# A change to a kernel

A Trainium2 kernel in raw Bass. Each change is traced through the code before it is run; then its result is given, and at the end why.

## The inputs

From the reference program:

~~~python
kernel_name = 'mk_recurrent_d1_jaxref_r8_1aa4d4'
_drawn_inputs = setup_inputs
def setup_inputs(seed: int=0):
    np.random.seed(seed)
    _w = jnp.asarray
    def _L0_attn_setup():
        import jax, jax.numpy as jnp
        import numpy as np
        DIM = 128
        DIM_HEADS = 128
        HEADS = 8
        DHEAD = DIM_HEADS // HEADS
        EPS = 1e-06
        def _l2norm(t, axis=-1):
            n = jnp.sqrt(jnp.sum(t * t, axis=axis, keepdims=True))
            return t / jnp.maximum(n, 1e-12)
        key = jax.random.key(seed)
        k1, k2, k3 = jax.random.split(key, 3)
        x = jax.random.normal(k1, (8, 512, DIM), dtype=jnp.float32)
        norm_weight = jnp.ones((DIM,), dtype=jnp.float32)
        w_qkv = jax.random.normal(k2, (3 * DIM_HEADS, DIM), dtype=jnp.float32) * (1.0 / np.sqrt(DIM))
        temperature = jnp.zeros((HEADS, 1, 1), dtype=jnp.float32)
        w_out = jax.random.normal(k3, (DIM, DIM_HEADS), dtype=jnp.float32) * (1.0 / np.sqrt(DIM_HEADS))
        return {'x': x, 'norm_weight': norm_weight, 'w_qkv': w_qkv, 'temperature': temperature, 'w_out': w_out}
    _L0_attn_in = _L0_attn_setup()
    def _L0_ffn_setup():
        import jax, jax.numpy as jnp
        import numpy as np
        B, S, D, E, F = (2, 256, 128, 8, 512)
        key = jax.random.key(seed)
        ks = jax.random.split(key, 4)
        return {'hidden_states': jax.random.normal(ks[0], (B, S, D), dtype=jnp.float32), 'Wr': jax.random.normal(ks[1], (D, E), dtype=jnp.float32) * (1.0 / np.sqrt(D)), 'W1': jax.random.normal(ks[2], (E, D, F), dtype=jnp.float32) * (1.0 / np.sqrt(D)), 'b1': jnp.zeros((E, F), dtype=jnp.float32), 'W2': jax.random.normal(ks[3], (E, F, D), dtype=jnp.float32) * (1.0 / np.sqrt(F)), 'b2': jnp.zeros((E, D), dtype=jnp.float32)}
    _L0_ffn_in = _L0_ffn_setup()
    _d = {'L0_attn_x': _L0_attn_in['x'], 'L0_attn_norm_weight': _L0_attn_in['norm_weight'], 'L0_attn_w_qkv': _L0_attn_in['w_qkv'], 'L0_attn_temperature': _L0_attn_in['temperature'], 'L0_attn_w_out': _L0_attn_in['w_out'], 'L0_ffn_Wr': _L0_ffn_in['Wr'], 'L0_ffn_W1': _L0_ffn_in['W1'], 'L0_ffn_b1': _L0_ffn_in['b1'], 'L0_ffn_W2': _L0_ffn_in['W2'], 'L0_ffn_b2': _L0_ffn_in['b2']}
    _x0 = _d['L0_attn_x']
    _d['L0_attn_x'] = jax.random.normal(jax.random.fold_in(jax.random.key(seed), 1), (2, 1024, 128), dtype=_x0.dtype)
    del _x0
    return _d
def setup_inputs(seed=0):
    import zlib
    import numpy as np
    out = dict(_drawn_inputs(seed))
    spreads = {'L0_attn_norm_weight': (1.0, 0.6),
     'L0_attn_temperature': (0.0, 2.0),
     'L0_ffn_b1': (0.0, 0.8),
     'L0_ffn_b2': (0.0, 0.8)}
    factors = {}
    for name, (base, spread) in spreads.items():
        noise = np.random.default_rng([zlib.crc32(name.encode()), seed]).standard_normal(out[name].shape)
        drawn = base * np.exp(spread * noise) if base else spread * noise
        out[name] = jnp.asarray(drawn.astype(out[name].dtype))
    for name, factor in factors.items():
        out[name] = (out[name] * factor).astype(out[name].dtype)
    return out
~~~

## The kernel

This version passes the check below. Parts that the changes do not touch are left out, as marked.

~~~python
from contextlib import ExitStack
import concourse.bass as bass
from concourse import mybir
F32 = mybir.dt.float32
BF16 = mybir.dt.bfloat16
I32 = mybir.dt.int32
ALU = mybir.AluOpType
ACT = mybir.ActivationFunctionType
AX_X = mybir.AxisListType.X
At = bass.IndirectOffsetOnAxis
P = 128
NB = 2
NJ = 16
JB = NJ // NB
T = P * NJ
E = 8
F = 512
FC = F // P
NT = T // P + E - 1
DH = 16
SHIFT = 7
WARM_UP = 5
RING = 4
XT_RING = 6
MAT_TURN = 3
SHIFTED, RSTD, RA, RB, HALF_P = P, P + 1, P + 2, P + 3, P + 4
ROW = P + 8
LN_EPS = 1e-5
RMS_EPS = 1e-6
NORM_FLOOR = 1e-12
OUTSIDE = -1e30
SLOT_CUTS = (0, 5)
SLOTS_POOL = 12
NOWHERE = 4 * T
def attention_of(turn):
    return [k for k in range(NT) if max(k + 1, MAT_TURN + k // 2) == turn]
def build(nc, x, norm_w, w_qkv, temperature, w_out, w_r, w1, b1, w2, b2, out):
    x_v = x.rearrange("b (p j) d -> b p j d", p=P)
    out_v = out.rearrange("b n d -> (b n) d")
    rows = nc.dram_tensor("token_rows", (T, ROW), F32).ap()
    rows_v = rows.rearrange("(b p j) r -> b p j r", b=NB, p=P)
    with ExitStack() as ctx:
        def sb(name, shape, dt=F32):
            return ctx.enter_context(nc.sbuf_tensor(name, shape, dt))
        def bank(name):
            return ctx.enter_context(nc.psum_tensor(name, [P, 512], F32))
        def sem(name):
            return ctx.enter_context(nc.semaphore(name))
        ident = sb("ident", [P, P])
        ones = sb("ones", [P, P])
        ones_bf = sb("ones_bf", [P, P], BF16)
        before = sb("before", [P, P], BF16)
        head_gap = sb("head_gap", [P, P])
# ... lines 54 to 61 left out
        id_j = sb("id_j", [P, NJ], BF16)
        warm_row = sb("warm_row", [P, F], BF16)
        xe = sb("xe", [P, NJ, ROW])
        wqkv = sb("wqkv", [P, 3, P])
# ... lines 66 to 73 left out
        mv = sb("mv", [P, NJ, 2])
        v12 = sb("v12", [P, 2, NJ])
        root = sb("root", [P, 2, NJ])
        shift = sb("shift", [P, 2, NJ])
        rs = sb("rs", [P, 2, NJ])
        rt = sb("rt", [P, 2, NJ])
# ... lines 80 to 113 left out
        gram = sb("gram", [P, NB, P])
# ... lines 115 to 117 left out
        ni = sb("ni", [P, NB * P + NB])
        nt_ = sb("nt_", [P, NB * P + NB])
# ... lines 120 to 132 left out
        xTs = [sb(f"xTs{i}", [P, P]) for i in range(XT_RING)]
# ... lines 134 to 139 left out
        banks = [bank(f"bank{i}") for i in range(8)]
        hT_ps, xT_ps, y_ps, s_ps = banks[4:6], banks[6:8], (banks[0], banks[3]), banks[1:3]
# ... lines 142 to 144 left out
        slots_ps = banks[6][:, 0:2 * NT].rearrange("p (g t) -> p g t", g=2)
        wT_ps = banks[7]
        gram_ps = banks[7][:, 0:NB * P].rearrange("p (b c) -> p b c", b=NB)
        gw_ps = banks[0][:, :].rearrange("p (b c) -> p b c", b=NB)
        sim_ps = banks[1][:, 0:NB * P].rearrange("p (b c) -> p b c", b=NB)
        norm_ps = banks[2][:, 0:NB * P + NB]
        b1_ps = banks[3][:, 0:FC * NT].rearrange("p (c t) -> p c t", c=FC)
        mid_ps = banks[3][:, 0:NB * P].rearrange("p (b c) -> p b c", b=NB)
        mat_ps = banks[2][:, 0:NB * P].rearrange("p (b c) -> p b c", b=NB)
        x_in = [sem(f"x_in{i}") for i in range(NJ // 4)]
        att_w_in = sem("att_w_in")
# ... lines 156 to 161 left out
        pool_step, dve_step = sem("pool_step"), sem("dve_step")
        warm_ready, ident_ready, const_ready = sem("warm_ready"), sem("ident_ready"), sem("const_ready")
        var_ready, root_ready, rs_ready = sem("var_ready"), sem("root_ready"), sem("rs_ready")
        shift_ready = sem("shift_ready")
        wmean_done, wrc_ready, ln_ready = sem("wmean_done"), sem("wrc_ready"), sem("ln_ready")
        xT_tok_done, xT_tok_ready = sem("xT_tok_done"), sem("xT_tok_ready")
# ... lines 168 to 173 left out
            sem("scalars_ready"), sem("from_ready"), sem("to_ready"), sem("tables_ready"))
        b1t_done, b1t_ready = sem("b1t_done"), sem("b1t_ready")
        wT_done, wT_ready, temp_done = sem("wT_done"), sem("wT_ready"), sem("temp_done")
        gram_done, gram_ready, gw_done, gw_ready = sem("gram_done"), sem("gram_ready"), sem("gw_done"), sem("gw_ready")
        prod_ready, norm_done, n2_ready = sem("prod_ready"), sem("norm_done"), sem("n2_ready")
        nln_ready, nroot_ready, etemp_ready = sem("nln_ready"), sem("nroot_ready"), sem("etemp_ready")
        sim_ready, prob_ready, att_ready = sem("sim_ready"), sem("prob_ready"), sem("att_ready")
        mid_done, mid_ready, mat_done, mat_ready = sem("mid_done"), sem("mid_ready"), sem("mat_done"), sem("mat_ready")
        xn_ready, xT_done, xT_ready = sem("xn_ready"), sem("xT_done"), sem("xT_ready")
        hT_done, gelu_ready = sem("hT_done"), sem("gelu_ready")
        s_done, s0_ready, s_ready = sem("s_done"), sem("s0_ready"), sem("s_ready")
        y_done, z_ready, tanh_ready = sem("y_done"), sem("z_ready"), sem("tanh_ready")
        q_done, u_done, o_ready = sem("q_done"), sem("u_done"), sem("o_ready")
        def need(eng, semaphore, value):
            if not isinstance(value, int) or value > 0:
                eng.wait_ge(semaphore, value)
        biases = b2s[:].rearrange("p e d -> p (e d)")
        w1_v = w1.rearrange("e d f -> (e d) f")
        def offsets(engine, table, most):
            return nc.values_load_multi_w_load_instructions(
                table[0:1, :], engines=[engine], min_val=0, max_val=most,
                skip_runtime_bounds_check_because="an expert is 0 to 7 by its construction")[1]
        block = ctx.enter_context(nc.Block())
        @block.sync
        def _(sp):
            for i in range(NJ // 4):
                j = i * 4 % JB
                sp.dma_start(xe[:, i * 4:(i + 1) * 4, 0:P], x_v[i * 4 // JB, :, j:j + 4, :]).then_inc(x_in[i], 16)
            sp.dma_start(wqkv[:], w_qkv.rearrange("(s o) c -> o s c", s=3)).then_inc(att_w_in, 16)
            sp.dma_start(wout[:], w_out).then_inc(att_w_in, 16)
            sp.dma_start(w2s[:].rearrange("f (e c d) -> f e c d", e=E, c=FC),
                         w2.rearrange("e (c f) d -> f e c d", c=FC)).then_inc(w2_in, 16)
            sp.dma_start(b1s[:], b1).then_inc(b1_in, 16)
            sp.dma_start(b2s[:], b2.partition_broadcast(P)).then_inc(b2_in, 16)
            sp.wait_ge(scalars_ready, 1)
            for b in range(NB):
                sp.dma_start(rows_v[b], xe[:, b * JB:(b + 1) * JB, :]).then_inc(rows_out, 16)
            sp.wait_ge(tables_ready, 1)
            row_off = offsets(mybir.EngineType.SP, e128_at, (E - 1) * P)
            for k in range(NT):
                need(sp, hT_done, k - RING + 1)
                sp.dma_start(w1r[k % RING][:], w1_v[bass.ds(row_off[k], P), :]).then_inc(w1_in[k % RING], 16)
        @block.gpsimd
        def _(pool):
            steps = [0]
            def link(ins):
                steps[0] += 1
                ins.then_inc(pool_step, 1)
                pool.wait_ge(pool_step, steps[0])
            g = nc.gpsimd
            g.memset(ones_bf[:], 1.0)
            g.memset(warm_row[:], 0.0).then_inc(warm_ready, 1)
            link(g.memset(ones[:], 1.0))
            (g.affine_select(out=ident[:], in_=ones[:], compare_op=ALU.is_equal, fill=0.0, base=0,
                                 pattern=[[-1, P]], channel_multiplier=1)).then_inc(ident_ready, 1)
            g.memset(xe[:, :, SHIFTED:ROW], 0.0)
            g.memset(chosen[:, NJ:NJ + 1, :], 0.0)
            g.affine_select(out=before[:], in_=ones[:], compare_op=ALU.is_gt, fill=0.0, base=0,
                            pattern=[[1, P]], channel_multiplier=-1)
            g.iota(slot_iota[:], [[1, P]], base=0, channel_multiplier=0, allow_small_or_imprecise_dtypes=True)
            g.iota(tile_iota[:], [[1, NT]], base=0, channel_multiplier=0, allow_small_or_imprecise_dtypes=True)
            g.iota(tile_start[:], [[P, NT]], base=0, channel_multiplier=0, allow_small_or_imprecise_dtypes=True)
            g.iota(own_e[:], [[0, 1]], base=0, channel_multiplier=1, allow_small_or_imprecise_dtypes=True)
            g.iota(rev_e[:], [[-1, E]], base=E, channel_multiplier=0, allow_small_or_imprecise_dtypes=True)
            g.iota(id_p[:], [[T // NB, NB]], base=0, channel_multiplier=JB, allow_small_or_imprecise_dtypes=True)
            g.iota(id_j[:], [[0, NB], [1, JB]], base=1, channel_multiplier=0, allow_small_or_imprecise_dtypes=True)
            link(g.memset(earlier_e[:], float(P)))
            g.affine_select(out=earlier_e[:], in_=earlier_e[:], compare_op=ALU.is_gt, fill=0.0, base=0,
                            pattern=[[1, E], [-1, E]], channel_multiplier=0)
            link(g.memset(head_gap[:], 0.0))
            gap = head_gap[:].rearrange("p (h i) -> p h i", i=DH)
            link(g.affine_select(out=gap, in_=gap, compare_op=ALU.is_ge, fill=OUTSIDE, base=0,
                                 pattern=[[-DH, E], [0, DH]], channel_multiplier=1))
            link(g.affine_select(out=gap, in_=gap, compare_op=ALU.is_ge, fill=OUTSIDE, base=DH - 1,
                                 pattern=[[DH, E], [0, DH]], channel_multiplier=-1))
            hr = head_rows[:].rearrange("p (h i) -> p h i", i=DH)
            g.affine_select(out=hr, in_=ones[0:E, :].rearrange("p (h i) -> p h i", i=DH), compare_op=ALU.is_equal,
                            fill=0.0, base=0, pattern=[[-1, E], [0, DH]], channel_multiplier=1
                            ).then_inc(const_ready, 1)
            pool.wait_ge(rs_ready, 1)
            pool.wait_ge(shift_ready, 1)
            for j in range(0, NJ, 2):
                g.tensor_scalar(xr[:, j, :], xe[:, j, 0:P], rs[:, 1, j:j + 1], shift[:, 1, j:j + 1],
                                ALU.mult, ALU.add).then_inc(xr_pool, 1)
            pool.wait_ge(ab_ready, 1)
            for j in range(SLOTS_POOL, NJ):
                g.tensor_scalar(in_slot[:, j, :], slot_iota[:], ab_i[:, 1, j:j + 1], None, ALU.is_equal
                                ).then_inc(in_slot_pool, 1)
            pool.wait_ge(rows_out, 16 * NB)
            pool.wait_ge(from_ready, 1)
            for k in range(NT):
                if k >= 2:
                    pool.wait_ge(row_in[k % 2], 16 * (k // 2))
                g.indirect_dma_start(xg[:, k, :], None, rows, At(ap=from_row[:, k:k + 1], axis=0)
                                     ).then_inc(row_in[k % 2], 16)
            pool.wait_ge(to_ready, 1)
            for k in range(NT):
                pool.wait_ge(o_ready, k + 1)
                g.indirect_dma_start(out_v, At(ap=to_row[:, k:k + 1], axis=0), xg[:, k, 0:P], None,
                                     bounds_check=T - 1, oob_is_err=False).then_inc(result_out, 16)
            pool.wait_ge(result_out, 16 * NT)
        @block.vector
        def _(dve):
            v = nc.vector
            steps = [0]
            def link(ins):
                steps[0] += 1
                ins.then_inc(dve_step, 1)
                dve.wait_ge(dve_step, steps[0])
            def mark(ins):
                steps[0] += 1
                ins.then_inc(dve_step, 1)
                return steps[0]
            def after(count):
                dve.wait_ge(dve_step, count)
            for j in range(NJ):
                if j % 4 == 0:
                    dve.wait_ge(x_in[j // 4], 16)
                if j == 2:
                    dve.wait_ge(wmean_done, 1)
                    v.scalar_tensor_tensor(out=wrc[:], in0=wmean_ps, scalar=-1.0 / P, in1=wr[:],
                                           op0=ALU.mult, op1=ALU.add).then_inc(wrc_ready, 1)
                last = v.bn_stats(stats[:, j, :], xe[:, j, 0:P])
            link(last)
            for j in range(NJ):
                last = v.bn_aggr(mv[:, j, :], stats[:, j, :])
            link(last)
            var = mv[:, :, 1]
            v.tensor_scalar(v12[:, 0, :], var, LN_EPS, None, ALU.add)
            v.tensor_scalar(v12[:, 1, :], var, 1.0 + RMS_EPS, RMS_EPS * LN_EPS, ALU.mult, ALU.add
                            ).then_inc(var_ready, 1)
            dve.wait_ge(const_ready, 1)
            dve.wait_ge(logits_done, 1)
            rev = rev_e[:].unsqueeze(1).to_broadcast([P, NJ, E])
            max_at = mark(v.tensor_reduce(lmax[:], logits_ps, AX_X, ALU.max))
            dve.wait_ge(var_ready, 1)
            dve.wait_ge(root_ready, 1)
            root_at = mark(v.tensor_tensor(rt[:], root[:], root[:], ALU.mult))
            after(max_at)
            max_at = mark(v.tensor_tensor(is_max[:], logits_ps, lmax[:].unsqueeze(2).to_broadcast([P, NJ, E]),
                                          ALU.is_equal))
            after(root_at)
            root_at = mark(v.tensor_tensor(rt[:], rt[:], v12[:], ALU.mult))
            after(max_at)
            max_at = mark(v.tensor_tensor(is_max[:], is_max[:], rev, ALU.mult))
            after(root_at)
            root_at = mark(v.tensor_scalar(rt[:], rt[:], -0.5, 1.5, ALU.mult, ALU.add))
            after(max_at)
            max_at = mark(v.tensor_reduce(best[:], is_max[:], AX_X, ALU.max))
            after(root_at)
            v.tensor_tensor(rs[:], root[:], rt[:], ALU.mult).then_inc(rs_ready, 1)
            after(max_at)
            v.tensor_tensor(chosen[:, 0:NJ, :], rev, best[:].unsqueeze(2).to_broadcast([P, NJ, E]), ALU.is_equal
                            ).then_inc(chosen_ready, 1)
            dve.wait_ge(rs_ready, 1)
            v.scalar_tensor_tensor(out=shift[:], in0=mv[:, :, 0].unsqueeze(1).to_broadcast([P, 2, NJ]), scalar=-1.0,
                                   in1=rs[:], op0=ALU.mult, op1=ALU.mult).then_inc(shift_ready, 1)
            below_at = mark(v.tensor_tensor(below[:], logits_ps, lmax[:].unsqueeze(2).to_broadcast([P, NJ, E]),
                                            ALU.subtract))
            rfac_at = mark(v.tensor_tensor(rfac[:], rs[:, 0, :], v12[:, 0, :], ALU.mult))
            after(below_at)
            v.tensor_tensor(below[:], below[:], rs[:, 0, :].unsqueeze(2).to_broadcast([P, NJ, E]), ALU.mult
                            ).then_inc(below_ready, 1)
            after(rfac_at)
            link(v.tensor_tensor(rfac[:], rfac[:], rs[:, 1, :], ALU.mult))
            dve.wait_ge(shift_ready, 1)
            v.tensor_copy(xe[:, :, SHIFTED], shift[:, 0, :])
            v.tensor_copy(xe[:, :, RSTD], rs[:, 0, :])
            dve.wait_ge(rank_done, 1)
            dve.wait_ge(chosen_ready, 1)
            place_at = mark(v.tensor_scalar(tiles_i[:, 0, :], rank_ps[:, NJ, :], float(P - 1), None, ALU.add))
            dve.wait_ge(expo_ready, 1)
            p_at = mark(v.tensor_reduce(psum_e[:], expo[:], AX_X, ALU.add))
            after(place_at)
            place_at = mark(v.tensor_scalar(tiles_i[:, 1, :], tiles_i[:, 0, :], SHIFT, None, ALU.arith_shift_right))
            after(p_at)
            p_at = mark(v.reciprocal(p_max[:], psum_e[:]))
            after(place_at)
            place_at = mark(v.tensor_tensor(ee[:], earlier_e[:], tiles_i[:, 1, :].unsqueeze(1).to_broadcast([P, E, E]),
                                            ALU.mult))
            after(p_at)
            v.tensor_scalar(xe[:, :, HALF_P], p_max[:], 0.5, None, ALU.mult)
            after(place_at)
            place_at = mark(v.tensor_reduce(base[:], ee[:], AX_X, ALU.add))
            for b, at in enumerate((RA, RB)):
                half = slice(b * JB, (b + 1) * JB)
                last = v.scalar_tensor_tensor(out=xe[:, half, at], in0=p_max[:, half], scalar=0.5, in1=rfac[:, half],
                                              op0=ALU.mult, op1=ALU.mult)
            last.then_inc(scalars_ready, 1)
            after(place_at)
            et_at = mark(v.tensor_tensor(et[:], base[:, 1:E].unsqueeze(1).to_broadcast([P, NT, E - 1]),
                                         tile_start[:].unsqueeze(2).to_broadcast([P, NT, E - 1]), ALU.is_le))
            place_at = mark(v.tensor_tensor(place[:], rank_ps[:, 0:NJ, :], base[:].unsqueeze(1).to_broadcast([P, NJ, E]), ALU.add))
            after(et_at)
            et_at = mark(v.tensor_reduce(ef[:], et[:], AX_X, ALU.add))
            after(place_at)
            place_at = mark(v.tensor_tensor(place[:], place[:], chosen[:, 0:NJ, :], ALU.mult))
            after(et_at)
            v.tensor_scalar(e128_at[:], ef[0:1, :], float(P), None, ALU.mult)
            after(place_at)
            with nc.allow_low_precision(reason="sums of whole numbers below 2**24, and int32 holds them"):
                place_at = mark(v.tensor_reduce(pos_i[:], place[:], AX_X, ALU.add))
            v.tensor_scalar(e512_at[:], ef[0:1, :], float(F), None, ALU.mult)
            v.tensor_scalar(of_e[:], ef[0:E, :], own_e[:, 0:1], None, ALU.is_equal).then_inc(tables_ready, 1)
            after(place_at)
            v.tensor_scalar(ab_i[:, 0, :], pos_i[:], SHIFT, None, ALU.arith_shift_right)
            link(v.tensor_scalar(ab_i[:, 1, :], pos_i[:], P - 1, None, ALU.bitwise_and))
            v.tensor_copy(ab[:], ab_i[:]).then_inc(ab_ready, 1)
            dve.wait_ge(ab_ready, 1)
            v.tensor_tensor(in_tile[:], ab[:, 0, :].unsqueeze(2).to_broadcast([P, NJ, NT]),
                            tile_iota[:].unsqueeze(1).to_broadcast([P, NJ, NT]), ALU.is_equal).then_inc(in_tile_ready, 1)
            for lo, hi in zip(SLOT_CUTS, SLOT_CUTS[1:] + (SLOTS_POOL,)):
                v.tensor_tensor(in_slot[:, lo:hi, :], ab[:, 1, lo:hi].unsqueeze(2).to_broadcast([P, hi - lo, P]),
                                slot_iota[:].unsqueeze(1).to_broadcast([P, hi - lo, P]), ALU.is_equal
                                ).then_inc(in_slot_ready, 1)
                if lo == 0:
                    dve.wait_ge(in_tile_ready, 1)
                    v.tensor_tensor(tagged[:, :, 1, :], in_tile[:], id_j[:].unsqueeze(2).to_broadcast([P, NJ, NT]),
                                    ALU.mult).then_inc(tags_ready, 1)
            dve.wait_ge(slots_done, 1)
            link(v.tensor_copy(late[:], slots_ps[:, 1, :]))
            link(v.tensor_tensor(token1[:], late[:], slots_ps[:, 0, :], ALU.add))
            v.tensor_scalar(from_row[:], token1[:], -1.0, 0.0, ALU.add, ALU.max).then_inc(from_ready, 1)
            link(v.tensor_scalar(late[:], token1[:], 0.0, float(NOWHERE), ALU.is_equal, ALU.mult))
            link(v.tensor_tensor(token1[:], late[:], token1[:], ALU.add))
            v.tensor_scalar(to_row[:], token1[:], -1.0, None, ALU.add).then_inc(to_ready, 1)
            def keep_xT(k):
                dve.wait_ge(xT_done, k + 1)
                need(dve, s_done, k - XT_RING + 1)
                v.tensor_copy(xTs[k % XT_RING][:], xT_ps[k % 2][:, 0:P]).then_inc(xT_ready, 1)
            for b in range(NB):
                dve.wait_ge(gw_ready, 1)
                v.tensor_tensor(prod[:, b, :], gw[:, b, :], wqkT[:], ALU.mult).then_inc(prod_ready, 1)
            dve.wait_ge(norm_done, 1)
            v.tensor_scalar(n2[:], norm_ps, NORM_FLOOR * NORM_FLOOR, None, ALU.max).then_inc(n2_ready, 1)
            dve.wait_ge(n2_ready, 1)
            dve.wait_ge(nroot_ready, 1)
            link(v.tensor_tensor(nt_[:], ni[:], ni[:], ALU.mult))
            link(v.tensor_tensor(nt_[:], nt_[:], n2[:], ALU.mult))
            link(v.tensor_scalar(nt_[:], nt_[:], -0.5, 1.5, ALU.mult, ALU.add))
            link(v.tensor_tensor(ni[:], ni[:], nt_[:], ALU.mult))
            dve.wait_ge(etemp_ready, 1)
            link(v.tensor_scalar(qscale[:], ni[:, NB * P:], etemp[:, 0:1], None, ALU.mult))
            keep_xT(0)
            for b in range(NB):
                last = v.scalar_tensor_tensor(out=sim[:, b, :], in0=sim_ps[:, b, :], scalar=qscale[:, b:b + 1],
                                              in1=ni[:, b * P:(b + 1) * P], op0=ALU.mult, op1=ALU.mult)
            link(last)
            link(v.tensor_tensor(sim[:], sim[:], head_gap[:].unsqueeze(1).to_broadcast([P, NB, P]), ALU.add))
            link(v.tensor_reduce(smax[:], sim[:], AX_X, ALU.max))
            v.tensor_scalar(smax[:], smax[:], -1.0, None, ALU.mult).then_inc(sim_ready, 1)
            keep_xT(1)
            dve.wait_ge(prob_ready, 1)
            link(v.reciprocal(pinv[:], psumA[:]))
            for b in range(NB):
                last = v.tensor_scalar(att[:, b, :], prob[:, b, :], pinv[:, b:b + 1], None, ALU.mult)
            last.then_inc(att_ready, 1)
            def attention(k):
                dve.wait_ge(s0_ready, k + 1)
                row = xg[:, bass.ds(k, 1), :].rearrange("p a r -> p (a r)")
                acc = sg[:, bass.ds(k, 1), :].rearrange("p a r -> p (a r)")
                v.scalar_tensor_tensor(out=acc, in0=s_ps[k % 2][:, P:2 * P], scalar=row[:, RB:RB + 1], in1=acc,
                                       op0=ALU.mult, op1=ALU.add).then_inc(s_ready, 1)
            def ffn_out(k, odd):
                dve.wait_ge(y_done, k + 1)
                v.tensor_tensor(zs[odd][:], y_ps[odd][:, 0:P], biases[:, bass.ds(b_off[k], P)], ALU.add).then_inc(z_ready, 1)
            def gate(k, odd):
                dve.wait_ge(tanh_ready, k + 1)
                need(dve, u_done, k - RING + 1)
                v.scalar_tensor_tensor(out=qs[k % RING][:], in0=th[odd][:], scalar=1.0, in1=zs[odd][:],
                                       op0=ALU.add, op1=ALU.mult).then_inc(q_done, 1)
            def times_attention(k):
                acc = sg[:, bass.ds(k, 1), :].rearrange("p a r -> p (a r)")
                dve.wait_ge(q_done, k + 1)
                dve.wait_ge(s_ready, k + 1)
                need(dve, o_ready, k)
                v.tensor_tensor(us[:], qs[k % RING][:], acc, ALU.mult).then_inc(u_done, 1)
            def add_x(k):
                row = xg[:, bass.ds(k, 1), :].rearrange("p a r -> p (a r)")
                dve.wait_ge(u_done, k + 1)
                v.tensor_tensor(row[:, 0:P], us[:], row[:, 0:P], ALU.add).then_inc(o_ready, 1)
            def turn(i, odd):
                def on(k):
                    return 0 <= k < NT
                if on(i + 2):
                    keep_xT(i + 2)
                for k in attention_of(i - 1):
                    attention(k)
                if on(i - 2):
                    gate(i - 2, odd)
                for k in attention_of(i - 1):
                    times_attention(k)
                    add_x(k)
                if on(i - 1):
                    ffn_out(i - 1, 1 - odd)
            dve.wait_ge(b2_in, 16)
# ... lines 470 to 474 left out
        def _(act):
            a = nc.scalar
            act.dma_start(wr[:], w_r).then_inc(wr_in, 16)
            act.dma_start(nw[:], norm_w.rearrange("(c a) -> c a", a=1)).then_inc(att_w_in, 16)
            act.dma_start(temp[:], temperature.rearrange("h a b -> h (a b)")).then_inc(att_w_in, 16)
            a.preload_act_table_set("natural_log_exp_and_others")
            for g4 in range(4):
                act.wait_ge(xT_tok_done, g4 + 1)
                a.activation(xT[:, g4 * F:(g4 + 1) * F], banks[g4][:], ACT.Copy).then_inc(xT_tok_ready, 1)
            act.wait_ge(var_ready, 1)
            a.activation(root[:], v12[:], ACT.Ln).then_inc(ln_ready, 1)
            act.wait_ge(ln_ready, 1)
            a.activation(root[:], root[:], ACT.Exp, scale=-0.5).then_inc(root_ready, 1)
            act.wait_ge(wT_done, 1)
            act.wait_ge(att_w_in, 64)
            a.activation(wqkT[:], wT_ps[:, 0:2 * P], ACT.Copy, scale=nw[:, 0:1])
            a.activation(woutT[:], wT_ps[:, 2 * P:3 * P], ACT.Copy).then_inc(wT_ready, 1)
            act.wait_ge(temp_done, 1)
            a.activation(etemp[:], temp_ps, ACT.Exp).then_inc(etemp_ready, 1)
            act.wait_ge(rs_ready, 1)
            act.wait_ge(shift_ready, 1)
            for j in range(1, NJ, 2):
                a.activation(xr[:, j, :], xe[:, j, 0:P], ACT.Identity, bias=shift[:, 1, j:j + 1],
                             scale=rs[:, 1, j:j + 1]).then_inc(xr_act, 1)
                if j == 3:
                    act.wait_ge(below_ready, 1)
                    a.activation(expo[:], below[:], ACT.Exp).then_inc(expo_ready, 1)
            act.wait_ge(gram_done, NB)
            a.activation(gram[:], gram_ps, ACT.Copy).then_inc(gram_ready, 1)
            act.wait_ge(in_tile_ready, 1)
            for b in range(NB):
                half = slice(b * JB, (b + 1) * JB)
                last = a.activation(tagged[:, half, 0, :], in_tile[:, half, :], ACT.Copy, scale=id_p[:, b:b + 1])
            last.then_inc(id_tags_ready, 1)
            act.wait_ge(gw_done, 1)
            a.activation(gw[:], gw_ps, ACT.Copy).then_inc(gw_ready, 1)
            act.wait_ge(b1t_done, 1)
            a.activation(b1t[:], b1_ps, ACT.Copy).then_inc(b1t_ready, 1)
            act.wait_ge(n2_ready, 1)
            a.activation(ni[:], n2[:], ACT.Ln).then_inc(nln_ready, 1)
            act.wait_ge(nln_ready, 1)
            a.activation(ni[:], ni[:], ACT.Exp, scale=-0.5).then_inc(nroot_ready, 1)
            def normalise(k, odd):
                act.wait_ge(row_in[odd], 16 * (k // 2 + 1))
                need(act, xT_done, k - 1)
                a.activation(xns[odd][:], xg[:, k, 0:P], ACT.Identity, bias=xg[:, k, SHIFTED:SHIFTED + 1],
                             scale=xg[:, k, RSTD:RSTD + 1]).then_inc(xn_ready, 1)
            def attention(k):
                act.wait_ge(s_done, k + 1)
                a.activation(sg[:, bass.ds(k, 1), :].rearrange("p a r -> p (a r)"), s_ps[k % 2][:, 0:P], ACT.Copy,
                             scale=xg[:, bass.ds(k, 1), RA:RA + 1].rearrange("p a r -> p (a r)")
                             ).then_inc(s0_ready, 1)
            def gelu(k, odd):
                act.wait_ge(hT_done, k + 1)
                need(act, y_done, k - 1)
                for c in range(FC):
                    last = a.activation(gs[odd][:, c * P:(c + 1) * P], hT_ps[odd][:, c * P:(c + 1) * P], ACT.Gelu,
                                        bias=b1t[:, c, k:k + 1])
                last.then_inc(gelu_ready, 1)
            def tanh(k, odd):
                act.wait_ge(z_ready, k + 1)
                need(act, q_done, k - 1)
                a.activation(th[odd][:], zs[odd][:], ACT.Tanh,
                             scale=xg[:, bass.ds(k, 1), HALF_P:HALF_P + 1].rearrange("p a r -> p (a r)")
                             ).then_inc(tanh_ready, 1)
            def turn(i, odd):
                def on(k):
                    return not isinstance(i, int) or 0 <= k < NT
                for k in attention_of(i - 1):
                    attention(k)
                if on(i - 2):
                    tanh(i - 2, odd)
                if on(i + 3):
                    normalise(i + 3, 1 - odd)
                if on(i):
                    gelu(i, odd)
            normalise(0, 0)
            normalise(1, 1)
            act.wait_ge(sim_ready, 1)
            for b in range(NB):
                last = a.activation(prob[:, b, :], sim[:, b, :], ACT.Exp, bias=smax[:, b:b + 1],
                                    accum_out=psumA[:, b:b + 1])
            last.then_inc(prob_ready, 1)
            a.preload_act_table_set("gelu_and_others")
            normalise(2, 0)
            act.wait_ge(mid_done, 1)
            a.activation(mid[:], mid_ps, ACT.Copy).then_inc(mid_ready, 1)
            act.wait_ge(b1t_ready, 1)
            turn(0, 0)
            act.wait_ge(mat_done, 1)
            a.activation(mat[:].rearrange("p (b c) -> p b c", b=NB), mat_ps, ACT.Copy, scale=nw[:, 0:1]
                         ).then_inc(mat_ready, 1)
            for i in range(1, NT + 2):
                turn(i, i % 2)
        @block.tensor
        def _(pe):
            t = nc.tensor
            pe.wait_ge(warm_ready, 1)
            for _ in range(WARM_UP):
                t.matmul(banks[7][:], ones_bf[:], warm_row[:], start=True, stop=True)
            pe.wait_ge(ident_ready, 1)
            def transposes(g4):
                pe.wait_ge(x_in[g4], 16)
                for j in range(g4 * 4, g4 * 4 + 4):
                    last = t.transpose(banks[g4][:, (j % 4) * P:(j % 4 + 1) * P], xe[:, j, 0:P], ident[:])
                last.then_inc(xT_tok_done, 1)
            def logits(g4):
                pe.wait_ge(xT_tok_ready, g4 + 1)
                for j in range(g4 * 4, g4 * 4 + 4):
                    last = t.matmul(logits_ps[:, j, :], xT[:, j * P:(j + 1) * P], wrc[:], start=True, stop=True)
                if g4 == 3:
                    last.then_inc(logits_done, 1)
            transposes(0)
            pe.wait_ge(wr_in, 16)
            t.matmul(wmean_ps, ones[:], wr[:], start=True, stop=True).then_inc(wmean_done, 1)
            transposes(1)
            transposes(2)
# ... lines 592 to 598 left out
            t.transpose(wT_ps[:, 2 * P:3 * P], wout[:], ident[:]).then_inc(wT_done, 1)
            pe.wait_ge(const_ready, 1)
            t.matmul(temp_ps, head_rows[:], temp[:], start=True, stop=True).then_inc(temp_done, 1)
            def grams(b):
                for j in range(b * JB, (b + 1) * JB):
                    pe.wait_ge(xr_act if j % 2 else xr_pool, j // 2 + 1)
                    last = t.matmul(gram_ps[:, b, :], xr[:, j, :], xr[:, j, :],
                                    start=(j == b * JB), stop=(j == (b + 1) * JB - 1))
                last.then_inc(gram_done, 1)
            pe.wait_ge(chosen_ready, 1)
            t.matmul(rank_ps, before[:], chosen[:], start=True, stop=False, skip_group_check=True)
            for c in range(1, NJ + 1):
                last = t.matmul(rank_ps[:, c:, :], ones_bf[:], chosen[:, 0:NJ + 1 - c, :], start=False,
                                stop=(c == NJ), skip_group_check=True)
            last.then_inc(rank_done, 1)
            pe.wait_ge(wT_ready, 1)
            grams(0)
            grams(1)
            pe.wait_ge(etemp_ready, 1)
# ... lines 618 to 625 left out
            last.then_inc(slots_done, 1)
            pe.wait_ge(gram_ready, 1)
            for b in range(NB):
                last = t.matmul(gw_ps[:, b, :], gram[:, b, :], wqkT[:], start=True, stop=True)
            last.then_inc(gw_done, 1)
            pe.wait_ge(b1_in, 16)
            pe.wait_ge(tables_ready, 1)
            for c in range(FC):
                last = t.matmul(b1_ps[:, c, :], b1s[:, c * P:(c + 1) * P], of_e[:], start=True, stop=True)
            last.then_inc(b1t_done, 1)
            pe.wait_ge(gw_ready, 1)
            for b in range(NB):
                t.matmul(sim_ps[:, b, :], wqkT[:, 0:P], gw[:, b, P:2 * P], start=True, stop=True)
            for b in range(NB):
                pe.wait_ge(prod_ready, b + 1)
                t.matmul(norm_ps[:, b * P:(b + 1) * P], ones[:], prod[:, b, P:2 * P], start=True, stop=True)
                last = t.matmul(norm_ps[:, NB * P + b:NB * P + b + 1], prod[:, b, 0:P], ones[:, 0:1],
                                start=True, stop=True)
            last.then_inc(norm_done, 1)
            def middle():
                pe.wait_ge(att_ready, 1)
                for b in range(NB):
                    last = t.matmul(mid_ps[:, b, :], att[:, b, :], woutT[:], start=True, stop=True)
                last.then_inc(mid_done, 1)
            def matrices():
                pe.wait_ge(mid_ready, 1)
                for b in range(NB):
                    last = t.matmul(mat_ps[:, b, :], wqkv[:, 2, :], mid[:, b, :], start=True, stop=True)
                last.then_inc(mat_done, 1)
            def transpose_x(k, odd):
                pe.wait_ge(xn_ready, k + 1)
                need(pe, xT_ready, k - 1)
                t.transpose(xT_ps[odd][:, 0:P], xns[odd][:], ident[:]).then_inc(xT_done, 1)
            def product1(k, odd):
                pe.wait_ge(xT_ready, k + 1)
                pe.wait_ge(w1_in[k % RING], 16 * (k // RING + 1))
                need(pe, gelu_ready, k - 1)
                for c in range(FC):
                    last = t.matmul(hT_ps[odd][:, c * P:(c + 1) * P], w1r[k % RING][:, c * P:(c + 1) * P],
                                    xTs[k % XT_RING][:], start=True, stop=True)
                last.then_inc(hT_done, 1)
            def attention(k):
                need(pe, s_ready, k - 1)
                t.matmul(s_ps[k % 2][:, 0:NB * P], xTs[k % XT_RING][:], mat[:], start=True, stop=True).then_inc(s_done, 1)
            def product2(k, odd):
                pe.wait_ge(gelu_ready, k + 1)
                need(pe, z_ready, k - 1)
                for c in range(FC):
                    last = t.matmul(y_ps[odd][:, 0:P], gs[odd][:, c * P:(c + 1) * P], w2s[:, bass.ds(w_off[k] + c * P, P)],
                                    start=(c == 0), stop=(c == FC - 1))
                last.then_inc(y_done, 1)
            def turn(i, odd):
                def on(k):
                    return not isinstance(i, int) or 0 <= k < NT
                if on(i + 2):
                    transpose_x(i + 2, odd)
                if on(i + 1):
                    product1(i + 1, 1 - odd)
                for k in attention_of(i):
                    attention(k)
                if on(i - 1):
                    product2(i - 1, 1 - odd)
            pe.wait_ge(tables_ready, 1)
            w_off = offsets(mybir.EngineType.PE, e512_at, (E - 1) * F)
            turn(-2, 0)
            turn(-1, 1)
            turn(0, 0)
            middle()
            matrices()
            pe.wait_ge(w2_in, 16)
            for i in range(1, NT + 1):
                if i == MAT_TURN:
                    pe.wait_ge(mat_ready, 1)
                turn(i, i % 2)
_INS = ['L0_attn_x', 'L0_attn_norm_weight', 'L0_attn_w_qkv', 'L0_attn_temperature', 'L0_attn_w_out',
        'L0_ffn_Wr', 'L0_ffn_W1', 'L0_ffn_b1', 'L0_ffn_W2', 'L0_ffn_b2']
_OUTS = [((2, 1024, 128), 'float32')]
def kernel(**inputs):
    import numpy as _np
# ... lines 705 to 709 left out
    for name in _INS:
        a = _np.ascontiguousarray(inputs[name])
        arrays[f"in_{name}_dram"] = a
        args.append(nc.dram_tensor(f"in_{name}_dram", a.shape, _mybir.dt.from_np(a.dtype), kind="ExternalInput").ap())
    for i, (shape, dtype) in enumerate(_OUTS):
        dt = _mybir.dt.from_np(_np.dtype(dtype))
        args.append(nc.dram_tensor(f"out_{i}_dram", shape, dt, kind="ExternalOutput").ap())
# ... lines 717 to 721 left out
~~~

## The check

Each version is built for the chip and then run in the instruction-level simulator with its race detector on. The run must end, and the outputs must be finite and agree with the reference within bounds. A version can fail by a data race, a semaphore race, a deadlock, NaN or inf, wrong values, a read of memory that it has not written, or a refusal by the build. The simulator fills memory that was never written with NaN and refuses most reads of bytes that still belong to an earlier tile. The race detector takes semaphore waits and drains, with what follows from them, as order. Queue order serves between TensorE's matmuls and transposes, except in the row-tile case below; on another engine it does not order a compute instruction's write after an earlier compute instruction's read, whatever the distance. It also counts as data races, when nothing orders them, two engines on one PSUM bank and 32-partition quadrant, reads included; two matmuls from different row tiles of one tiling mode into one bank and quadrant; and two Pool instructions in which different Q7 cores both read or both write the same 16 partitions, the cores being counted from each operand's start partition. A wait on an engine's compute instruction covers its earlier compute instructions. Most reads of SBUF or PSUM bytes last written under another tensor's name are refused, padding included.

## Change 1, to the kernel above

~~~diff
--- before.py
+++ after.py
@@ -22,6 +22,7 @@
 WARM_UP = 5
 RING = 4
 XT_RING = 6
+EARLY = 3
 MAT_TURN = 3
 SHIFTED, RSTD, RA, RB, HALF_P = P, P + 1, P + 2, P + 3, P + 4
 ROW = P + 8
@@ -180,6 +181,7 @@
         sim_ready, prob_ready, att_ready = sem("sim_ready"), sem("prob_ready"), sem("att_ready")
         mid_done, mid_ready, mat_done, mat_ready = sem("mid_done"), sem("mid_ready"), sem("mat_done"), sem("mat_ready")
         xn_ready, xT_done, xT_ready = sem("xn_ready"), sem("xT_done"), sem("xT_ready")
+        xT_early = sem("xT_early")
         hT_done, gelu_ready = sem("hT_done"), sem("gelu_ready")
         s_done, s0_ready, s_ready = sem("s_done"), sem("s0_ready"), sem("s_ready")
         y_done, z_ready, tanh_ready = sem("y_done"), sem("z_ready"), sem("tanh_ready")
@@ -308,7 +310,7 @@
             max_at = mark(v.tensor_reduce(lmax[:], logits_ps, AX_X, ALU.max))
             dve.wait_ge(var_ready, 1)
             dve.wait_ge(root_ready, 1)
-            root_at = mark(v.tensor_tensor(rt[:], root[:], root[:], ALU.mult))
+            root_at = mark(v.scalar_tensor_tensor(out=rt[:], in0=root[:], scalar=-0.5, in1=root[:], op0=ALU.mult, op1=ALU.mult))
             after(max_at)
             max_at = mark(v.tensor_tensor(is_max[:], logits_ps, lmax[:].unsqueeze(2).to_broadcast([P, NJ, E]),
                                           ALU.is_equal))
@@ -317,17 +319,16 @@
             after(max_at)
             max_at = mark(v.tensor_tensor(is_max[:], is_max[:], rev, ALU.mult))
             after(root_at)
-            root_at = mark(v.tensor_scalar(rt[:], rt[:], -0.5, 1.5, ALU.mult, ALU.add))
+            v.scalar_tensor_tensor(out=rs[:], in0=rt[:], scalar=1.5, in1=root[:], op0=ALU.add, op1=ALU.mult
+                                   ).then_inc(rs_ready, 1)
             after(max_at)
             max_at = mark(v.tensor_reduce(best[:], is_max[:], AX_X, ALU.max))
-            after(root_at)
-            v.tensor_tensor(rs[:], root[:], rt[:], ALU.mult).then_inc(rs_ready, 1)
+            dve.wait_ge(rs_ready, 1)
+            v.scalar_tensor_tensor(out=shift[:], in0=mv[:, :, 0].unsqueeze(1).to_broadcast([P, 2, NJ]), scalar=-1.0,
+                                   in1=rs[:], op0=ALU.mult, op1=ALU.mult).then_inc(shift_ready, 1)
             after(max_at)
             v.tensor_tensor(chosen[:, 0:NJ, :], rev, best[:].unsqueeze(2).to_broadcast([P, NJ, E]), ALU.is_equal
                             ).then_inc(chosen_ready, 1)
-            dve.wait_ge(rs_ready, 1)
-            v.scalar_tensor_tensor(out=shift[:], in0=mv[:, :, 0].unsqueeze(1).to_broadcast([P, 2, NJ]), scalar=-1.0,
-                                   in1=rs[:], op0=ALU.mult, op1=ALU.mult).then_inc(shift_ready, 1)
             below_at = mark(v.tensor_tensor(below[:], logits_ps, lmax[:].unsqueeze(2).to_broadcast([P, NJ, E]),
                                             ALU.subtract))
             rfac_at = mark(v.tensor_tensor(rfac[:], rs[:, 0, :], v12[:, 0, :], ALU.mult))
@@ -397,10 +398,6 @@
             link(v.tensor_scalar(late[:], token1[:], 0.0, float(NOWHERE), ALU.is_equal, ALU.mult))
             link(v.tensor_tensor(token1[:], late[:], token1[:], ALU.add))
             v.tensor_scalar(to_row[:], token1[:], -1.0, None, ALU.add).then_inc(to_ready, 1)
-            def keep_xT(k):
-                dve.wait_ge(xT_done, k + 1)
-                need(dve, s_done, k - XT_RING + 1)
-                v.tensor_copy(xTs[k % XT_RING][:], xT_ps[k % 2][:, 0:P]).then_inc(xT_ready, 1)
             for b in range(NB):
                 dve.wait_ge(gw_ready, 1)
                 v.tensor_tensor(prod[:, b, :], gw[:, b, :], wqkT[:], ALU.mult).then_inc(prod_ready, 1)
@@ -408,13 +405,11 @@
             v.tensor_scalar(n2[:], norm_ps, NORM_FLOOR * NORM_FLOOR, None, ALU.max).then_inc(n2_ready, 1)
             dve.wait_ge(n2_ready, 1)
             dve.wait_ge(nroot_ready, 1)
-            link(v.tensor_tensor(nt_[:], ni[:], ni[:], ALU.mult))
+            link(v.scalar_tensor_tensor(out=nt_[:], in0=ni[:], scalar=-0.5, in1=ni[:], op0=ALU.mult, op1=ALU.mult))
             link(v.tensor_tensor(nt_[:], nt_[:], n2[:], ALU.mult))
-            link(v.tensor_scalar(nt_[:], nt_[:], -0.5, 1.5, ALU.mult, ALU.add))
-            link(v.tensor_tensor(ni[:], ni[:], nt_[:], ALU.mult))
+            link(v.scalar_tensor_tensor(out=ni[:], in0=nt_[:], scalar=1.5, in1=ni[:], op0=ALU.add, op1=ALU.mult))
             dve.wait_ge(etemp_ready, 1)
             link(v.tensor_scalar(qscale[:], ni[:, NB * P:], etemp[:, 0:1], None, ALU.mult))
-            keep_xT(0)
             for b in range(NB):
                 last = v.scalar_tensor_tensor(out=sim[:, b, :], in0=sim_ps[:, b, :], scalar=qscale[:, b:b + 1],
                                               in1=ni[:, b * P:(b + 1) * P], op0=ALU.mult, op1=ALU.mult)
@@ -422,12 +417,15 @@
             link(v.tensor_tensor(sim[:], sim[:], head_gap[:].unsqueeze(1).to_broadcast([P, NB, P]), ALU.add))
             link(v.tensor_reduce(smax[:], sim[:], AX_X, ALU.max))
             v.tensor_scalar(smax[:], smax[:], -1.0, None, ALU.mult).then_inc(sim_ready, 1)
-            keep_xT(1)
             dve.wait_ge(prob_ready, 1)
             link(v.reciprocal(pinv[:], psumA[:]))
             for b in range(NB):
                 last = v.tensor_scalar(att[:, b, :], prob[:, b, :], pinv[:, b:b + 1], None, ALU.mult)
             last.then_inc(att_ready, 1)
+            def keep_xT(k):
+                dve.wait_ge(xT_done, k + 1)
+                need(dve, s_done, k - XT_RING + 1)
+                v.tensor_copy(xTs[k % XT_RING][:], xT_ps[k % 2][:, 0:P]).then_inc(xT_ready, 1)
             def attention(k):
                 dve.wait_ge(s0_ready, k + 1)
                 row = xg[:, bass.ds(k, 1), :].rearrange("p a r -> p (a r)")
@@ -455,7 +453,7 @@
             def turn(i, odd):
                 def on(k):
                     return 0 <= k < NT
-                if on(i + 2):
+                if EARLY <= i + 2 < NT:
                     keep_xT(i + 2)
                 for k in attention_of(i - 1):
                     attention(k)
@@ -499,13 +497,13 @@
                 if j == 3:
                     act.wait_ge(below_ready, 1)
                     a.activation(expo[:], below[:], ACT.Exp).then_inc(expo_ready, 1)
-            act.wait_ge(gram_done, NB)
-            a.activation(gram[:], gram_ps, ACT.Copy).then_inc(gram_ready, 1)
             act.wait_ge(in_tile_ready, 1)
             for b in range(NB):
                 half = slice(b * JB, (b + 1) * JB)
                 last = a.activation(tagged[:, half, 0, :], in_tile[:, half, :], ACT.Copy, scale=id_p[:, b:b + 1])
             last.then_inc(id_tags_ready, 1)
+            act.wait_ge(gram_done, NB)
+            a.activation(gram[:], gram_ps, ACT.Copy).then_inc(gram_ready, 1)
             act.wait_ge(gw_done, 1)
             a.activation(gw[:], gw_ps, ACT.Copy).then_inc(gw_ready, 1)
             act.wait_ge(b1t_done, 1)
@@ -548,15 +546,21 @@
                     normalise(i + 3, 1 - odd)
                 if on(i):
                     gelu(i, odd)
+            def keep_early(k):
+                act.wait_ge(xT_done, k + 1)
+                a.activation(xTs[k][:], xT_ps[k % 2][:, 0:P], ACT.Copy).then_inc(xT_early, 1)
             normalise(0, 0)
             normalise(1, 1)
+            keep_early(0)
+            keep_early(1)
+            normalise(2, 0)
+            keep_early(2)
             act.wait_ge(sim_ready, 1)
             for b in range(NB):
                 last = a.activation(prob[:, b, :], sim[:, b, :], ACT.Exp, bias=smax[:, b:b + 1],
                                     accum_out=psumA[:, b:b + 1])
             last.then_inc(prob_ready, 1)
             a.preload_act_table_set("gelu_and_others")
-            normalise(2, 0)
             act.wait_ge(mid_done, 1)
             a.activation(mid[:], mid_ps, ACT.Copy).then_inc(mid_ready, 1)
             act.wait_ge(b1t_ready, 1)
@@ -570,8 +574,10 @@
         def _(pe):
             t = nc.tensor
             pe.wait_ge(warm_ready, 1)
-            for _ in range(WARM_UP):
-                t.matmul(banks[7][:], ones_bf[:], warm_row[:], start=True, stop=True)
+            def keep_warm(count, bank):
+                for _ in range(count):
+                    t.matmul(bank[:], ones_bf[:], warm_row[:], start=True, stop=True)
+            keep_warm(WARM_UP, banks[7])
             pe.wait_ge(ident_ready, 1)
             def transposes(g4):
                 pe.wait_ge(x_in[g4], 16)
@@ -605,6 +611,7 @@
                     last = t.matmul(gram_ps[:, b, :], xr[:, j, :], xr[:, j, :],
                                     start=(j == b * JB), stop=(j == (b + 1) * JB - 1))
                 last.then_inc(gram_done, 1)
+            keep_warm(3, banks[0])
             pe.wait_ge(chosen_ready, 1)
             t.matmul(rank_ps, before[:], chosen[:], start=True, stop=False, skip_group_check=True)
             for c in range(1, NJ + 1):
@@ -642,6 +649,7 @@
                 last = t.matmul(norm_ps[:, NB * P + b:NB * P + b + 1], prod[:, b, 0:P], ones[:, 0:1],
                                 start=True, stop=True)
             last.then_inc(norm_done, 1)
+            keep_warm(8, banks[5])
             def middle():
                 pe.wait_ge(att_ready, 1)
                 for b in range(NB):
@@ -652,12 +660,17 @@
                 for b in range(NB):
                     last = t.matmul(mat_ps[:, b, :], wqkv[:, 2, :], mid[:, b, :], start=True, stop=True)
                 last.then_inc(mat_done, 1)
+            def wait_kept(k):
+                if 0 <= k < EARLY:
+                    pe.wait_ge(xT_early, k + 1)
+                elif k >= EARLY:
+                    pe.wait_ge(xT_ready, k + 1 - EARLY)
             def transpose_x(k, odd):
                 pe.wait_ge(xn_ready, k + 1)
-                need(pe, xT_ready, k - 1)
+                wait_kept(k - 2)
                 t.transpose(xT_ps[odd][:, 0:P], xns[odd][:], ident[:]).then_inc(xT_done, 1)
             def product1(k, odd):
-                pe.wait_ge(xT_ready, k + 1)
+                wait_kept(k)
                 pe.wait_ge(w1_in[k % RING], 16 * (k // RING + 1))
                 need(pe, gelu_ready, k - 1)
                 for c in range(FC):
@@ -690,8 +703,11 @@
             turn(-2, 0)
             turn(-1, 1)
             turn(0, 0)
+            keep_warm(8, banks[0])
             middle()
+            keep_warm(1, banks[0])
             matrices()
+            keep_warm(2, banks[0])
             pe.wait_ge(w2_in, 16)
             for i in range(1, NT + 1):
                 if i == MAT_TURN:
~~~

### Trace

1. The hunks in order.
- Constant `EARLY = 3`; new semaphore `xT_early`.
- DVE: the Newton step for `rs` is fused (`rt`, `root`, `v12`, `rs_ready`); the `shift` write moves ahead of `chosen`.
- DVE: `keep_xT(0)` and `keep_xT(1)` are removed; the Newton step for `ni` is fused; `turn` copies only for `EARLY <= i + 2 < NT`.
- ACT: the `gram` copy (bank 7) moves after the `tagged` copies.
- ACT: `keep_early(0..2)` copies `xT_ps[k % 2]` (banks 6, 7) into `xTs[k]`; `normalise(2, 0)` moves ahead of the softmax.
- PE: `keep_warm` writes whole banks: bank 0 after the `temp_ps` matmul, bank 5 after `norm_done`, bank 0 around `middle()` and `matrices()`.
- PE: `wait_kept` replaces the waits on `xT_ready`.

2. Newton arithmetic. Now `rt = (root * -0.5) * root`, then `rt * v12`, then `rs = (rt + 1.5) * root`. That equals the old `root * (1.5 - 0.5 root² v12)`. The second and third steps follow `after(root_at)`, the first follows `dve.wait_ge(root_ready, 1)`, and `shift` follows `dve.wait_ge(rs_ready, 1)`. `chosen` still follows `after(max_at)` on the `best` reduce. The `ni` chain has the same form, each step under `link`. All operands are SBUF tiles starting at partition 0. Values are unchanged up to rounding.

3. Counts on `xT_early` and `xT_ready`. ACT raises `xT_early` to 1, 2, 3 for k = 0, 1, 2. DVE's first copy is k = 3, in its turn 1, giving `xT_ready` = k − 2. `wait_kept(3)` asks 1, and `wait_kept(22)` asks 20, with NT = 16 + 7 = 23 and 20 copies for k = 3..22. `transpose_x(2)` waits `xT_early >= 1` before rewriting bank 6, `transpose_x(4)` waits 3, and `transpose_x(5)` waits `xT_ready >= 1`. PE `attention(k)` in turn ≥ k + 1 follows `product1(k)`, which holds `wait_kept(k)`. DVE's write of `xTs[0]` at k = 6 waits `s_done >= 1`, which follows `xT_early >= 1` on PE. The counts agree.

4. Can ACT and PE wait in a cycle? PE turn −2 transposes 0 after `xn_ready >= 1`. Turn −1 transposes 1 and runs `product1(0)` after `xT_early >= 1`. Turn 0 transposes 2 after `xn_ready >= 3`. ACT issues normalise 0, 1, keep 0, 1, then `normalise(2, 0)` needing `xT_done >= 1`, then keep 2 needing `xT_done >= 3`. Of PE's increments, `sim_ready` needs none later than `norm_done`, given before the turns. `product1(1)` has `need(pe, gelu_ready, 0)`, which emits nothing. Then `prob_ready`, `att_ready`, `mid_done` follow in a chain. No cycle forms.

5. The moved `gram` copy. `id_tags_ready` now comes first and needs `in_tile_ready`, which rests on `rank_done` and `expo_ready`, both raised earlier. PE waits `gram_ready` only after `slots_done`. Bank 7 is next written by `transpose_x(1)`, after `pe.wait_ge(gram_ready, 1)`. That wait orders it.

6. ACT's new reads of banks 6 and 7. DVE reads `slots_ps` in bank 6 before `from_ready`; the gather waits `from_ready`, `normalise(0)` waits `row_in`, so both the transpose and `keep_early(0)` come later. Each copy waits `xT_done >= k + 1`, so it reads written columns 0:128. These reads are ordered.

7. `keep_warm(3, banks[0])` before `chosen_ready`. ACT's copy of bank 0 raises `xT_tok_ready` to 1, and `logits(0)` waits for it. The calls of `logits`, and the banks of `logits_ps`, `wmean_ps`, `rank_ps` and `temp_ps`, are left out (lines 142 to 144, 592 to 598). The printed lines show no conflicting reader here.

8. `keep_warm(8, banks[5])` after `norm_done`. The next printed use is `product1(1)` into `hT_ps[1]`, on PE in queue order with `start=True`. If `rank_ps` or `logits_ps` lies in bank 5, DVE's reads precede `tables_ready` or the later `slots_done` inputs, which PE waited on. This closes on `pe.wait_ge(tables_ready, 1)` and the slot chain.

9. `keep_warm(8, banks[0])` after turn 0. Bank 0 holds `gw_ps`, read by ACT before `gw_ready`, which PE waited on. DVE reads `gw` in SBUF, not PSUM. Bank 0 is also `y_ps[0]`, first written in PE turn 1 by `product2(0, 0)`, after all warm matmuls in queue order. DVE's `ffn_out(0)` reads it after `y_done >= 1`, which covers the earlier PE writes. The accumulation opens with `start=(c == 0)`. All three warm groups on bank 0 are ordered.

10. Waits that left with `keep_xT(0)`: `dve.wait_ge(xT_done, 1)`. What else did it order? It stood just before DVE's read of `sim_ps` in bank 1. The sim matmuls precede the norm matmuls, and `dve.wait_ge(norm_done, 1)` covers them. That read stays ordered.

11. On the PE side, `product1(0)` waited `xT_ready >= 1`, which put PE after DVE's `qscale` step and so after the `norm_ps` read; `product1(1)` put it after the `sim_ps` reads. Who writes banks 1, 2 and 3 next? `matrices()` writes bank 2 after `mid_ready`, which follows `att_ready`, a DVE increment after both reads. `middle()` writes bank 3 after `att_ready`; ACT's `b1_ps` read precedes `prob_ready` on ACT, and `att_ready` follows `prob_ready`. `s_ps` (banks 1, 2) is first written in turn 3, since `attention_of` gives max(1, 3) = 3 for k = 0, after `mat_ready`. All are covered through `att_ready`.

12. The moved `normalise(2, 0)` writes `xns[0]` after `need(act, xT_done, 1)`, so the transpose of k = 0 has finished reading it. It reads `xg[:, 2]` after `row_in[0] >= 32`. Pool issues gather 4 only after `row_in[0] >= 32`, so the count is met by gathers 0 and 2 alone. Identity and Copy now run under the ln/exp set; the Trainium skill page "ScalarE: Activation LUTs" states that such cheap functions are in every set.

13. DVE `keep_xT(3)` reads bank 7 after `xT_done >= 4`; `transpose_x(3)` waited `xT_early >= 2`, so ACT's read of bank 7 is finished. `keep_xT(4)` on bank 6 follows `xT_early >= 3` the same way. `transpose_x(3)` needs `xn_ready >= 4` from ACT turn 0, which follows `mid_done`; PE runs `middle()` before turn 1, and `matrices()` needs only `mid_ready`. ACT turn 0's `gelu(0)` needs `hT_done >= 1`, already given.

14. No fault appears in the printed lines. The riskiest new access is `keep_warm(3, banks[0])`, a whole-bank write issued while DVE still reads `logits_ps` and ACT reads `temp_ps`; for the printed reader of bank 0 it is closed by `pe.wait_ge(xT_tok_ready, g4 + 1)`. The version is expected to pass.

Verdict before the run: it passes the check (chance of passing: 72 in 100).

### Result

The version passed the check.

## Why change 1 passed

A near version failed with a data race:

~~~text
PsumBankConflict: PSUM bank conflict (core 0): PE WRITE(bank1) and the earlier DVE READ(bank1) both use PSUM bank 1, partitions 0-31, and nothing orders them: the earlier instruction is DVE instruction #89 and engine PE is only synchronized with DVE instructions through #83.
[cut]
~~~

From that version to this one:

~~~diff
--- before.py
+++ after.py
@@ -704,9 +704,9 @@
             turn(-1, 1)
             turn(0, 0)
-            keep_warm(8, banks[1])
+            keep_warm(8, banks[0])
             middle()
-            keep_warm(1, banks[1])
+            keep_warm(1, banks[0])
             matrices()
-            keep_warm(2, banks[1])
+            keep_warm(2, banks[0])
             pe.wait_ge(w2_in, 16)
             for i in range(1, NT + 1):
~~~

The riskiest lines are the whole-bank warm matmuls after `turn(0, 0)`. The check counts two engines on one PSUM bank and quadrant as a race unless a wait orders them. The Trainium skill page "PSUM — Partial Sum Buffer" states that such a collision raises an error and corrupts reads.

At that point PE has passed `wait_kept`, which for k < 3 waits on ACT's `xT_early`. Of its direct waits on DVE, the one that reaches furthest is `pe.wait_ge(prod_ready, b + 1)`. Through ACT, which waits on `n2_ready` before it raises `xn_ready`, PE is also ordered after DVE's write of `n2`, and no further. DVE reads `sim_ps` (bank 1) later, and PE is first ordered after that read by `att_ready` inside `middle()`.

The near version's `keep_warm(8, banks[1])` stands before `middle()`. The message reports a PE write of bank 1 against DVE #89, with PE synchronized only through #83. Counting the printed DVE instructions from 1, waits left aside, the write of `n2` is #83 and the two `sim_ps` reads are #88 and #89, so the message names the second read. In the earlier kernel, `product1(1)` waited for `xT_ready` at 2, raised by `keep_xT(1)` after those reads; the change removed that.

Bank 0 holds because ACT's read of `gw_ps` is covered by `pe.wait_ge(gw_ready, 1)`, and DVE's later `ffn_out(0)` waits `y_done` ≥ 1, which covers PE's earlier writes. The chip was not run.

The trace in hindsight. The forecast was right. Step 9 decided it, closing bank 0 on `gw_ready` and `y_done`; step 11 saw that only `att_ready` now orders PE after the `sim_ps` reads. Steps 7 and 8 rested on left-out lines: the `logits` calls and the banks of `logits_ps`, `rank_ps`, `wmean_ps` and `temp_ps`. The pass settles, for the simulator, that `keep_warm(3, banks[0])` and `keep_warm(8, banks[5])` meet no unordered reader. Step 14 ranked the first of those riskiest, while the near run shows the danger at the group before `middle()`.

To carry over. When filler matmuls are added on a PSUM bank, list every other engine's reads and writes of that bank: for each earlier access find the PE wait before the filler that follows it, and for each later access find that engine's wait that follows an increment of the filler or of a later matmul. Recheck this when the same change moves PE's waits from one engine's semaphore to another's.
